# A change to a kernel

A Trainium2 kernel in Tile for eight cores. Each change is traced through the code before it is run; then its result is given, and at the end why.

## The inputs

From the reference program:

~~~python
kernel_name = 'mk_adj_preln_d2_adj_128_641b36'
def setup_float32(seed: int = 0):
    np.random.seed(seed)
    _w = jnp.asarray
    def _rec_inputs():
        import jax
        import jax.numpy as jnp
        _gk = jax.random.key(0)
        x = -0.003407 + 1.001 * jax.random.normal(jax.random.fold_in(_gk, 1), (3327, 128), jnp.float32)
        _a = jax.random.bernoulli(jax.random.fold_in(_gk, 2), 0.00961827, (3327, 3327))
        _a = jnp.logical_or(_a, jnp.swapaxes(_a, -1, -2))
        _a = jnp.logical_or(_a, jnp.eye(3327, dtype=bool))
        _af = _a.astype(jnp.float32)
        _af = _af * jax.random.uniform(jax.random.fold_in(_gk, 3), (3327, 3327), jnp.float32, 0.05, 1)
        adj = _af
        return x, adj
    x, adj = _rec_inputs()
    def _L0_gnn_setup():
        import jax, jax.numpy as jnp
        import numpy as np
        N = 1024
        IN_DIM = 128
        OUT_DIM = 128
        HEADS = 4
        def _gatv2_head(x, A_shape, w1, w2, a, Wlin):
            x1 = x @ w1
            x2 = x @ w2
            E = jax.nn.leaky_relu(x1[:, None, :] + x2[None, :, :], negative_slope=0.01)
            s = E @ a
            s = jnp.tanh(s / 8.0) * 8.0
            s = jnp.exp(s) * A_shape
            s = s / jnp.sum(s, axis=-1, keepdims=True)
            out = s @ x @ Wlin.T
            return jax.nn.leaky_relu(out, negative_slope=0.01)
        key = jax.random.key(0)
        ks = jax.random.split(key, 7)
        x = jax.random.normal(ks[0], (N, IN_DIM), dtype=jnp.float32)
        A_shape = jax.random.uniform(ks[1], (N, N), dtype=jnp.float32)
        w1 = jax.random.normal(ks[2], (HEADS, IN_DIM, OUT_DIM), dtype=jnp.float32)
        w2 = jax.random.normal(ks[3], (HEADS, IN_DIM, OUT_DIM), dtype=jnp.float32)
        a = jax.random.normal(ks[4], (HEADS, OUT_DIM), dtype=jnp.float32)
        Wlin = jax.random.normal(ks[5], (HEADS, OUT_DIM, IN_DIM), dtype=jnp.float32) * (1.0 / np.sqrt(IN_DIM))
        w = jax.random.normal(ks[6], (OUT_DIM * HEADS, OUT_DIM), dtype=jnp.float32)
        return {'x': x, 'A_shape': A_shape, 'w1': w1, 'w2': w2, 'a': a, 'Wlin': Wlin, 'w': w}
    _L0_gnn_all = _L0_gnn_setup()
    _L0_gnn_in = {k: v for k, v in _L0_gnn_all.items() if k in ('w1', 'w2', 'a', 'Wlin', 'w', )}
    del _L0_gnn_all
    def _L1_gnn_setup():
        import jax, jax.numpy as jnp
        import numpy as np
        N = 8192
        IN_DIM = 128
        OUT_DIM = 128
        EDGE_P = 0.002
        key = jax.random.key(0)
        k1, k2, k3, k4 = jax.random.split(key, 4)
        H = jax.random.normal(k1, (N, IN_DIM), dtype=jnp.float32)
        A = (jax.random.uniform(k2, (N, N)) < EDGE_P).astype(jnp.float32)
        limit = np.sqrt(6.0 / (IN_DIM + OUT_DIM)).astype(np.float32)
        W = jax.random.uniform(k3, (OUT_DIM, IN_DIM), minval=-limit, maxval=limit, dtype=jnp.float32)
        bound = 1.0 / np.sqrt(IN_DIM)
        b = jax.random.uniform(k4, (OUT_DIM,), minval=-bound, maxval=bound, dtype=jnp.float32)
        return {'H': H, 'A': A, 'W': W, 'b': b}
    _L1_gnn_all = _L1_gnn_setup()
    _L1_gnn_in = {k: v for k, v in _L1_gnn_all.items() if k in ('W', 'b', )}
    del _L1_gnn_all
    return {
        "x": x,
        "adj": adj,
        "L0_gnn_w1": _L0_gnn_in["w1"],
        "L0_gnn_w2": _L0_gnn_in["w2"],
        "L0_gnn_a": _L0_gnn_in["a"],
        "L0_gnn_Wlin": _L0_gnn_in["Wlin"],
        "L0_gnn_w": _L0_gnn_in["w"],
        "L1_gnn_W": _L1_gnn_in["W"],
        "L1_gnn_b": _L1_gnn_in["b"],
    }
def setup_inputs():
    return {k: jnp.asarray(v).astype(jnp.bfloat16) for k, v in setup_float32(0).items()}
~~~

## The kernel

This version passes the check below. Lines that stand in the diff are not repeated here, as marked.

~~~python
import numpy as np
import ml_dtypes
import concourse.bass as bass
from concourse import mybir
# ... lines 5 to 10 stand in the diff
N = 3327
D = 128
H = 4
C = 104
NB = 32
R = 416
RT = 4
# ... lines 18 to 23 stand in the diff
    ap = ap.unsqueeze(axis)
    shape = list(ap.shape)
    shape[axis] = n
    return ap.broadcast_to(shape)
def kernel(tc, ins, outs):
    nc = tc.nc
    x, adj = ins["x"], ins["adj"]
    out = outs[0]
# ... lines 32 to 146 stand in the diff
            nc.vector.tensor_copy(x1T[:, h, :], ps[:, 0:R])
            for q in range(8):
                ps = PP.tile([128, 512], F32, name="pfx")
                nc.tensor.matmul(ps[:, 0:R], w2[:, h, :], hT[:, q * R:(q + 1) * R], start=True, stop=True)
                nc.vector.tensor_copy(x2T[:, h, q * R:(q + 1) * R], ps[:, 0:R])
        with tc.For_i(0, NP, 1) as ip:
            ST = P.tile([C, NB, 128], BF, name="STf")
            with tc.For_i(0, 32, 1) as r:
                sc = PP.tile([C, H, NB], F32, name="pfs")
                th = P.tile([C, H, NB], F32, name="thf")
                for h in range(H):
                    b1 = P.tile([128, 1], F32, name="b1f")
                    nc.vector.tensor_copy(b1[:], x1T[:, h, bass.ds(ip * 32 + r, 1)])
                    z = P.tile([128, NB * C], BF, name="zf", bufs=2)
                    nc.scalar.activation(z[:], x2T[:, h, :], AF.Identity, bias=b1[:])
                    nc.vector.scalar_tensor_tensor(z[:], z[:], ALPHA, z[:], OP.mult, OP.max)
                    for b in range(NB):
                        nc.tensor.matmul(sc[:, h, b:b + 1], z[:, b * C:(b + 1) * C], aT[:, h:h + 1], start=True, stop=True)
                nc.scalar.activation(th[:], sc[:], AF.Tanh, scale=0.125)
                nc.scalar.activation(th[:], th[:], AF.Exp, scale=8.0)
                col = nc.snap((r // 16) * 64 + r % 16)
                for h in range(H):
                    nc.vector.tensor_tensor(ST[:, :, bass.ds(col + 16 * h, 1)],
                                            th[:, h, :].unsqueeze(2), AT[:, :, bass.ds(ip * 32 + r, 1)], OP.mult)
            pn = PP.tile([128, 512], F32, name="pfx")
            for b in range(NB):
# ... lines 173 to 192 stand in the diff
            nc.tensor.matmul(ps[:], wlT[:, h, :], numT[:, h, :], start=True, stop=True)
            zl = P.tile([128, R], F32, name="zl", bufs=2)
            nc.scalar.mul(zl[:], ps[:], ALPHA)
            nc.vector.tensor_tensor(lh[:, h, :], ps[:], zl[:], OP.max)
        px = PP.tile([C, RT, D], F32, name="px")
        for t in range(RT):
            for h in range(H):
                nc.tensor.matmul(px[:, t, :], lh[:, h, t * C:(t + 1) * C], wo[:, h, :], start=(h == 0), stop=(h == H - 1))
        xn = P.tile([C, RT, D], F32, name="xn")
        nc.vector.tensor_tensor(xn[:], px[:], xo[:], OP.add)
        st = P.tile([C, RT, 6], F32, name="st2")
        mv = P.tile([C, RT, 2], F32, name="mv2")
        ve = P.tile([C, RT], F32, name="ve2")
        rs = P.tile([C, RT], F32, name="rs2")
        nm = P.tile([C, RT], F32, name="nm2")
        mh = P.tile([C, RT], F32, name="mh2")
        nc.vector.memset(mh[:], -0.5)
        for t in range(RT):
            nc.vector.bn_stats(st[:, t, :], xn[:, t, :])
            nc.vector.bn_aggr(mv[:, t, :], st[:, t, :])
        nc.vector.tensor_scalar(ve[:], mv[:, :, 1], EPS, None, OP.add)
        nc.gpsimd.tensor_tensor(rs[:], ve[:], mh[:], OP.pow)
        nc.vector.scalar_tensor_tensor(nm[:], mv[:, :, 0], -1.0, rs[:], OP.mult, OP.mult)
        h2 = P.tile([C, RT, D], BF, name="h2")
        for t in range(RT):
            nc.scalar.activation(h2[:, t, :], xn[:, t, :], AF.Relu, bias=nm[:, t:t + 1], scale=rs[:, t:t + 1])
        ps = PP.tile([128, R], BF, name="pt")
        for t in range(RT):
            nc.tensor.transpose(ps[:, t * C:(t + 1) * C], h2[:, t, :], ident[0:C, 0:C])
        h2T = P.tile([128, R], BF, name="h2T")
        nc.vector.tensor_copy(h2T[:], ps[:])
        zs = P.tile([128, RT * D], BF, name="zs")
        nc.vector.memset(zs[:], 0.0)
        ph = PP.tile([C, RT, D], F32, name="px")
        for t in range(RT):
            nc.tensor.matmul(ph[:, t, :], h2T[:, t * C:(t + 1) * C], wgT[:], start=True, stop=False)
            nc.tensor.matmul(ph[:, t, :], ones[0:1, 0:C], brow[:], start=False, stop=True)
        for t in range(RT):
            nc.vector.tensor_scalar(zs[0:C, t * D:(t + 1) * D], ph[:, t, :], dinv[:, t:t + 1], None, OP.mult)
        za = P.tile([128, 8, RT * D], BF, name="za")
        with tc.collective(replica_groups=[list(range(8))], shared_outs=[za[:]], sems=1) as cc:
# ... lines 234 to 244 stand in the diff
        nc.vector.tensor_tensor(y[:], py[:], zs[0:C, :].rearrange("p (t d) -> p t d", t=RT), OP.add)
        for t in range(RT):
            nc.scalar.activation(y[:, t, :], y[:, t, :], AF.Relu, scale=dinv[:, t:t + 1])
        nc.vector.tensor_tensor(yo[0:C, :].rearrange("p (t d) -> p t d", t=RT), y[:], xn[:], OP.add)
        ya = P.tile([128, 8, RT * D], BF, name="ya")
        with tc.collective(replica_groups=[list(range(8))], shared_outs=[ya[:]], sems=1) as cc:
            (recv,) = cc.sems
            cc.remote_dma_broadcast_einops(ya[:], yo[:], remote_sem=recv, repeat="R p f -> S p R f")
            cc.wait_inc(recv, 16, acquire=[ya[:]])
        yv = ya[0:C].rearrange("p r (t d) -> p (r t) d", d=D)
        nc.sync.dma_start(out=out[0:3 * C, :].rearrange("(b p) d -> p b d", p=C), in_=yv[:, 0:3, :])
        nc.scalar.dma_start(out=out[3 * C:R - 1, :], in_=yv[0:C - 1, 3, :])
        nc.sync.dma_start(out=out[R - 1:N, :].rearrange("(b p) d -> p b d", p=C), in_=yv[:, 4:NB, :])
~~~

## The check

Each version is built for the chip and then run in the instruction-level simulator with its race detector on. The run must end, and the outputs must be finite and agree with the reference within bounds. A version can fail by a data race, a semaphore race, a deadlock, NaN or inf, wrong values, a read of memory that it has not written, or a refusal by the build. The simulator fills memory that was never written with NaN and refuses most reads of bytes that still belong to an earlier tile. Tile gives a tile its slot at its first write; tiles of one tag take their slots in the order in which the code first writes them, while other ready work may be reordered; a deadlock over slots is found when the kernel is built.

## Change 1, to the kernel above

~~~diff
--- before.py
+++ after.py
@@ -5,6 +5,7 @@
 dt = mybir.dt
 OP = mybir.AluOpType
 AF = mybir.ActivationFunctionType
+E = mybir.EngineType
 BF = dt.bfloat16
 F32 = dt.float32
 PSUM = bass.MemoryType.PSUM
@@ -18,6 +19,11 @@
 NP = 13
 EPS = 1e-5
 ALPHA = 0.01
+SEG = 13
+NSEG = 8
+CAP = 64
+NF = 56
+WX = H * D
 def input_shard_spec():
     return {}
 def bc(ap, axis, n):
@@ -32,115 +38,552 @@
     pid = nc.partition_id()
     start = nc.snap(pid * R - ((pid + 7) // 8), min_val=0, max_val=N - R)
     ident_d = nc.inline_tensor(np.eye(128).astype(ml_dtypes.bfloat16), name="ident_c")
+    wt = np.zeros((C, 248), np.float32)
+    for p in range(C):
+        wt[p, 120 + p // SEG] = 2.0 ** (p % SEG)
+    wt_d = nc.inline_tensor(wt.astype(ml_dtypes.bfloat16), name="wt_c")
+    mkd = nc.dram_tensor("mkd", [NB * NSEG, R], F32)
+    x1d = nc.dram_tensor("x1d", [R, WX], BF)
+    p1d = nc.dram_tensor("p1d", [R, NB * H], BF)
+    ljd = nc.dram_tensor("ljd", [NP, NB, 2, CAP], BF)
+    lid = nc.dram_tensor("lid", [NP, NB, 2, CAP], BF)
     with tc.tile_pool(name="keep", bufs=1) as K:
         ident = K.tile([128, 128], BF, name="ident")
-        nc.sync.dma_start(out=ident[:], in_=ident_d[:, :])
         AT = K.tile([C, NB, R], BF, name="AT")
         h1 = K.tile([C, NB, D + 2], BF, name="h1")
-        hT = K.tile([128, NB * C], BF, name="hT")
         hTo = K.tile([128, R], BF, name="hTo")
         xo = K.tile([C, RT, D], BF, name="xo")
         w1 = K.tile([128, H, D], BF, name="w1")
         w2 = K.tile([128, H, D], BF, name="w2")
         aT = K.tile([128, H], BF, name="aT")
+        a2 = K.tile([128, H, 2], BF, name="a2")
         wlT = K.tile([128, H, D], BF, name="wlT")
         wo = K.tile([128, H, D], BF, name="wo")
         wgT = K.tile([128, D], BF, name="wgT")
         brow = K.tile([1, D], BF, name="brow")
         ones = K.tile([128, 128], BF, name="ones")
+        onef = K.tile([128, 1], F32, name="onef")
         dinv = K.tile([C, RT], F32, name="dinv")
-        numN = K.tile([128, NP, D], BF, name="numN")
-        nc.vector.memset(ones[:], 1.0)
-        nc.vector.memset(h1[:, :, D:D + 2], 1.0)
-        with tc.tile_pool(name="pro", bufs=1) as P, tc.tile_pool(name="prop", bufs=2, space=PSUM) as PP:
-            xs = P.tile([C, NB + RT, D], BF, name="xs")
-            nc.sync.dma_start(out=xs[:, 0:4, :], in_=x[0:R, :].rearrange("(b p) d -> p b d", p=C))
-            nc.sync.dma_start(out=xs[:, 4:NB, :], in_=x[R - 1:N, :].rearrange("(b p) d -> p b d", p=C))
-            nc.sync.dma_start(out=xs[:, NB:, :], in_=x[bass.ds(start, R), :].rearrange("(b p) d -> p b d", p=C))
-            nc.scalar.dma_start(out=w2[:], in_=ins["L0_gnn_w2"][:, :, :].rearrange("h d f -> d h f"))
-            nc.scalar.dma_start(out=w1[:], in_=ins["L0_gnn_w1"][:, :, :].rearrange("h d f -> d h f"))
-            nc.scalar.dma_start(out=wo[:], in_=ins["L0_gnn_w"][:, :].rearrange("(h o) f -> o h f", o=D))
-            nc.scalar.dma_start(out=brow[:], in_=ins["L1_gnn_b"][:].unsqueeze(0))
-            wln = P.tile([128, H + 1, D], BF, name="wln")
-            nc.scalar.dma_start(out=wln[:, 0:H, :], in_=ins["L0_gnn_Wlin"][:, :, :].rearrange("h o d -> o h d"))
-            nc.scalar.dma_start(out=wln[:, H, :], in_=ins["L1_gnn_W"][:, :])
-            an = P.tile([H, D], BF, name="an")
-            nc.scalar.dma_start(out=an[:], in_=ins["L0_gnn_a"][:, :])
-            An = P.tile([C, RT, NB * C], BF, name="An")
-            nc.vector.memset(An[:, :, R:R + 1], 0.0)
+        nnz = K.tile([1, 1], F32, name="nnz")
+        flag = K.tile([1, 1], dt.int32, name="flag")
+        cnt = K.tile([128, 2 * 4], F32, name="cnt")
+        prow = K.tile([128, 1], F32, name="prow")
+        idk = K.tile([128, 128], F32, name="idk")
+        numT = K.tile([128, H, R], BF, name="numT")
+        with tc.tile_pool(name="xsp", bufs=1) as X, tc.tile_pool(name="lst", bufs=1) as Z:
+            XS = [[X.tile([128, 8, WX], BF, name=f"xs{v}{g}") for g in range(4)] for v in range(2)]
+            nc.vector.memset(cnt[:], 0.0)
+            PL = [X.tile([128, 2, NB, H], BF, name=f"pl{v}") for v in range(2)]
+            with tc.manual_schedule(engines={E.PE, E.Activation, E.DVE, E.Pool, E.SP}):
+                ed = Edges(tc, Z, locals())
+                with (tc.tile_pool(name="pro", bufs=1) as P,
+                      tc.tile_pool(name="prop", bufs=2, space=PSUM) as PP):
+                    prologue(tc, ins, start, P, PP, ed, locals())
+                edge_scores(tc, ed, locals())
+        fl = nc.values_load(flag[0:1, 0:1], min_val=0, max_val=1)
+        with tc.If(fl != 0):
+            dense_scores(tc, ident, AT, h1, hTo, w1, w2, aT, numT)
+        layer_tail(tc, out, ident, AT, ones, xo, wlT, wo, wgT, brow, dinv, numT)
+def prologue(tc, ins, start, P, PP, ed, v):
+    nc = tc.nc
+    x, adj = ins["x"], ins["adj"]
+    (ident, AT, h1, hTo, xo, w1, w2, aT, a2, wlT, wo, wgT, brow, ones, onef, dinv, nnz, prow, idk, XS, PL) = [
+        v[k] for k in "ident AT h1 hTo xo w1 w2 aT a2 wlT wo wgT brow ones onef dinv nnz prow idk XS PL".split()]
+    mkd, x1d, p1d = v["mkd"], v["x1d"], v["p1d"]
+    An = P.tile([C, RT, NB * C], BF, name="An")
+    nc.vector.memset(An[:, :, R:R + 1], 0.0)
+    rows = adj[bass.ds(start, R), :].rearrange("(t p) c -> p t c", p=C)
+    xs = P.tile([C, NB + RT, D], BF, name="xs")
+    wt = P.tile([C, 248], BF, name="wt")
+    nc.sync.dma_start(out=ident[:], in_=v["ident_d"][:, :])
+    nc.scalar.dma_start(out=xs[:, 4:NB, :], in_=x[R - 1:N, :].rearrange("(b p) d -> p b d", p=C))
+    nc.sync.dma_start(out=xs[:, 0:4, :], in_=x[0:R, :].rearrange("(b p) d -> p b d", p=C))
+    nc.sync.dma_start(out=An[:, :, 0:R], in_=rows[:, :, 0:R])
+    nc.scalar.dma_start(out=An[:, :, R + 1:2 * R], in_=rows[:, :, R:2 * R - 1])
+    nc.sync.dma_start(out=wt[:], in_=v["wt_d"][:, :])
+    nc.sync.dma_start(out=An[:, :, 2 * R:4 * R], in_=rows[:, :, 2 * R - 1:4 * R - 1])
+    nc.scalar.dma_start(out=xs[:, NB:, :], in_=x[bass.ds(start, R), :].rearrange("(b p) d -> p b d", p=C))
+    for q in range(2, 4):
+        nc.sync.dma_start(out=An[:, :, 2 * R * q:2 * R * (q + 1)], in_=rows[:, :, 2 * R * q - 1:2 * R * (q + 1) - 1])
+    nc.sync.dma_start(out=w1[:], in_=ins["L0_gnn_w1"][:, :, :].rearrange("h d f -> d h f"))
+    nc.sync.dma_start(out=w2[:], in_=ins["L0_gnn_w2"][:, :, :].rearrange("h d f -> d h f"))
+    an = P.tile([H, D], BF, name="an")
+    nc.sync.dma_start(out=an[:], in_=ins["L0_gnn_a"][:, :])
+    wln = P.tile([128, H + 1, D], BF, name="wln")
+    nc.sync.dma_start(out=wln[:, 0:H, :], in_=ins["L0_gnn_Wlin"][:, :, :].rearrange("h o d -> o h d"))
+    nc.sync.dma_start(out=wln[:, H, :], in_=ins["L1_gnn_W"][:, :])
+    nc.sync.dma_start(out=wo[:], in_=ins["L0_gnn_w"][:, :].rearrange("(h o) f -> o h f", o=D))
+    nc.sync.dma_start(out=brow[:], in_=ins["L1_gnn_b"][:].unsqueeze(0))
+    nc.vector.memset(ones[:], 1.0)
+    nc.vector.memset(onef[:], 1.0)
+    nc.vector.memset(h1[:, :, D:D + 2], 1.0)
+    nc.gpsimd.iota(prow[:], [[0, 1]], base=0, channel_multiplier=1, allow_small_or_imprecise_dtypes=True)
+    nc.gpsimd.iota(idk[:], [[1, 128]], base=0, channel_multiplier=0, allow_small_or_imprecise_dtypes=True)
+    nc.vector.tensor_scalar(idk[:], idk[:], float(2 ** SEG), None, OP.mult)
+    nb = NB + RT
+    st = P.tile([C, nb, 6], F32, name="st")
+    mv = P.tile([C, nb, 2], F32, name="mv")
+    rs = P.tile([C, nb], F32, name="rs")
+    ve = P.tile([C, nb], F32, name="ve")
+    nm = P.tile([C, nb], F32, name="nm")
+    mh = P.tile([C, nb], F32, name="mh")
+    ho = P.tile([C, RT, D], BF, name="ho")
+    nc.vector.memset(mh[:], -0.5)
+    chunk = [range(NB, nb)] + [range(8 * k, 8 * k + 8) for k in range(4)]
+    def stats(k):
+        r = chunk[k]
+        for b in r:
+            nc.vector.bn_stats(st[:, b, :], xs[:, b, :])
+        for b in r:
+            nc.vector.bn_aggr(mv[:, b, :], st[:, b, :])
+        e = slice(r[0], r[-1] + 1)
+        nc.vector.tensor_scalar(ve[:, e], mv[:, e, 1], EPS, None, OP.add)
+        nc.gpsimd.tensor_tensor(rs[:, e], ve[:, e], mh[:, e], OP.pow)
+    def shift(k):
+        r = chunk[k]
+        e = slice(r[0], r[-1] + 1)
+        nc.vector.scalar_tensor_tensor(nm[:, e], mv[:, e, 0], -1.0, rs[:, e], OP.mult, OP.mult)
+    def norm(b):
+        dst = h1[:, b, 0:D] if b < NB else ho[:, b - NB, :]
+        nc.scalar.activation(dst, xs[:, b, :], AF.Relu, bias=nm[:, b:b + 1], scale=rs[:, b:b + 1])
+    def norm_pool(b):
+        nc.gpsimd.tensor_scalar(h1[:, b, 0:D], xs[:, b, :], rs[:, b:b + 1], nm[:, b:b + 1], OP.mult, OP.add)
+    mks = P.tile([128, 2, R], F32, name="mks")
+    nzc = P.tile([C, 16], F32, name="nzc")
+    pm = [None]
+    mks_of = {}
+    def masks(q):
+        if q % 8 == 0:
+            pm[0] = PP.tile([128, R], F32, name="pm")
+        for k in range(2):
+            b = 2 * q + k
+            o = 120 - 8 * (b % 16)
+            nc.tensor.matmul(pm[0][:], wt[:, o:o + 128], mks_of[q][:, k, :], start=(b % 16 == 0), stop=(b % 16 == 15))
+        if q % 8 == 7:
+            half = q // 8
+            nc.vector.tensor_copy(mks[:, half, :], pm[0][:])
+            nc.sync.dma_start(out=mkd[half * 128:(half + 1) * 128, :], in_=mks[:, half, :])
+    stats(1)
+    for q in range(16):
+        ps = PP.tile([C, 2, R], BF, name="pat", tag="pt", bufs=3)
+        for k in range(2):
             for t in range(RT):
-                rows = adj[bass.ds(start + t * C, C), :]
-                nc.sync.dma_start(out=An[:, t, 0:R], in_=rows[:, 0:R])
-                nc.scalar.dma_start(out=An[:, t, R + 1:], in_=rows[:, R:N])
-            nb = NB + RT
-            st = P.tile([C, nb, 6], F32, name="st")
-            mv = P.tile([C, nb, 2], F32, name="mv")
-            rs = P.tile([C, nb], F32, name="rs")
-            ve = P.tile([C, nb], F32, name="ve")
-            nm = P.tile([C, nb], F32, name="nm")
-            mh = P.tile([C, nb], F32, name="mh")
-            nc.vector.memset(mh[:], -0.5)
-            for b in range(nb):
-                nc.vector.bn_stats(st[:, b, :], xs[:, b, :])
-                nc.vector.bn_aggr(mv[:, b, :], st[:, b, :])
-            nc.vector.tensor_scalar(ve[:], mv[:, :, 1], EPS, None, OP.add)
-            nc.gpsimd.tensor_tensor(rs[:], ve[:], mh[:], OP.pow)
-            nc.vector.scalar_tensor_tensor(nm[:], mv[:, :, 0], -1.0, rs[:], OP.mult, OP.mult)
-            ho = P.tile([C, RT, D], BF, name="ho")
-            for b in range(nb):
-                dst = h1[:, b, 0:D] if b < NB else ho[:, b - NB, :]
-                nc.vector.tensor_scalar(dst, xs[:, b, :], rs[:, b:b + 1], nm[:, b:b + 1], OP.mult, OP.add)
-            nc.vector.tensor_scalar(h1[:, :, 0:D], h1[:, :, 0:D], 0.0, None, OP.max)
-            nc.vector.tensor_scalar(ho[:], ho[:], 0.0, None, OP.max)
-            nc.vector.tensor_copy(xo[:], xs[:, NB:, :])
-            for q in range(4):
-                ps = PP.tile([128, 8 * C], BF, name="ptr")
-                for k in range(8):
-                    nc.tensor.transpose(ps[:, k * C:(k + 1) * C], h1[:, 8 * q + k, 0:D], ident[0:C, 0:C])
-                nc.scalar.copy(hT[:, 8 * q * C:8 * (q + 1) * C], ps[:])
-            ps = PP.tile([128, 8 * C], BF, name="ptr")
-            for k in range(RT):
-                nc.tensor.transpose(ps[:, k * C:(k + 1) * C], ho[:, k, :], ident[0:C, 0:C])
-            nc.scalar.copy(hTo[:], ps[:, 0:R])
-            ps = PP.tile([128, (H + 1) * D], BF, name="ptr")
-            for k in range(H + 1):
-                nc.tensor.transpose(ps[:, k * D:(k + 1) * D], wln[:, k, :], ident[:])
-            nc.scalar.copy(wlT[:], ps[:, 0:H * D])
-            nc.scalar.copy(wgT[:], ps[:, H * D:])
-            ps = PP.tile([128, H], BF, name="ptr")
-            nc.tensor.transpose(ps[:], an[:], ident[0:H, 0:H])
-            nc.scalar.copy(aT[:], ps[:])
-            for q in range(NB // 2):
-                ps = PP.tile([C, 2, R], BF, name="pat")
-                for k in range(2):
-                    for t in range(RT):
-                        b = 2 * q + k
-                        nc.tensor.transpose(ps[:, k, t * C:(t + 1) * C], An[:, t, b * C:(b + 1) * C], ident[0:C, 0:C])
-                if q % 2:
-                    nc.scalar.copy(AT[:, 2 * q:2 * q + 2, :], ps[:])
-                else:
-                    nc.vector.tensor_copy(AT[:, 2 * q:2 * q + 2, :], ps[:])
-            pd = PP.tile([C, RT], F32, name="pd")
-            for t in range(RT):
-                for b in range(NB):
-                    nc.tensor.matmul(pd[:, t:t + 1], AT[:, b, t * C:(t + 1) * C], ones[0:C, 0:1], start=(b == 0), stop=(b == NB - 1))
-            dg = P.tile([C, RT], F32, name="dg")
-            pos = P.tile([C, RT], F32, name="pos")
-            dp = P.tile([C, RT], F32, name="dp")
-            nc.vector.tensor_scalar(dg[:], pd[:], 1.0, None, OP.add)
-            nc.vector.tensor_scalar(pos[:], dg[:], 0.0, None, OP.is_gt)
-            nc.vector.tensor_tensor(dg[:], dg[:], pos[:], OP.mult)
-            nc.vector.tensor_scalar(dp[:], pos[:], -1.0, 1.0, OP.mult, OP.add)
-            nc.vector.tensor_tensor(dg[:], dg[:], dp[:], OP.add)
-            nc.gpsimd.tensor_tensor(dp[:], dg[:], mh[:, 0:RT], OP.pow)
-            nc.vector.tensor_tensor(dinv[:], dp[:], pos[:], OP.mult)
-        dense_scores(tc, AT, h1, hT, hTo, w1, w2, aT, numN)
-        layer_tail(tc, out, ident, AT, ones, xo, wlT, wo, wgT, brow, dinv, numN)
-def dense_scores(tc, AT, h1, hT, hTo, w1, w2, aT, numN):
+                b = 2 * q + k
+                nc.tensor.transpose(ps[:, k, t * C:(t + 1) * C], An[:, t, b * C:(b + 1) * C], ident[0:C, 0:C])
+        nc.scalar.copy(AT[:, 2 * q:2 * q + 2, :], ps[:])
+        mk = P.tile([C, 2, R], BF, name="mk", bufs=4)
+        mks_of[q] = mk
+        nc.vector.tensor_scalar(mk[:], AT[:, 2 * q:2 * q + 2, :], 0.0, 0.0, OP.not_equal, OP.add, accum_out=nzc[:, q:q + 1])
+        if q >= 2:
+            masks(q - 2)
+        if q == 0:
+            stats(2)
+        if q == 1:
+            shift(1)
+            stats(0)
+        if q == 3:
+            shift(2)
+            stats(3)
+        if q == 5:
+            shift(0)
+            stats(4)
+        if q == 6:
+            shift(3)
+        if q == 8:
+            shift(4)
+        if q in (7, 9, 11):
+            for b in chunk[{7: 0, 9: 1, 11: 2}[q]]:
+                norm(b)
+        if q in (9, 12):
+            for b in chunk[{9: 3, 12: 4}[q]]:
+                norm_pool(b)
+    masks(14)
+    masks(15)
+    ps = PP.tile([128, H], BF, name="ptr", tag="pt", bufs=3)
+    nc.tensor.transpose(ps[:], an[:], ident[0:H, 0:H])
+    nc.scalar.copy(aT[:], ps[:])
+    for k in range(2):
+        nc.scalar.copy(a2[:, :, k], ps[:])
+    wa = P.tile([128, 2, H], BF, name="wa")
+    pss = []
+    for u, w in enumerate((w1, w2)):
+        ps = PP.tile([128, H, D], BF, name="ptr", tag="pt", bufs=3)
+        for h in range(H):
+            nc.tensor.transpose(ps[:, h, :], w[:, h, :], ident[:])
+        wT = P.tile([128, H, D], BF, name="wT", bufs=2)
+        nc.scalar.copy(wT[:], ps[:])
+        pss.append(wT)
+    ps = PP.tile([128, 8 * C], BF, name="ptr", tag="pt", bufs=3)
+    for k in range(RT):
+        nc.tensor.transpose(ps[:, k * C:(k + 1) * C], ho[:, k, :], ident[0:C, 0:C])
+    nc.scalar.copy(hTo[:], ps[:, 0:R])
+    for u in range(2):
+        pa = PP.tile([128, H], F32, name="px2")
+        for h in range(H):
+            nc.tensor.matmul(pa[:, h:h + 1], pss[u][:, h, :], aT[:, h:h + 1], start=True, stop=True)
+        nc.scalar.mul(wa[:, u, :], pa[:], ALPHA)
+    x1 = P.tile([C, RT, WX], BF, name="x1")
+    p1 = P.tile([C, RT, NB, H], BF, name="p1")
+    for t in range(RT):
+        pw = PP.tile([C, 512], F32, name="px2")
+        nc.tensor.matmul(pw[:], hTo[:, t * C:(t + 1) * C], w1[:].rearrange("d h f -> d (h f)"), start=True, stop=True)
+        if t % 2:
+            nc.scalar.copy(x1[:, t, :], pw[:])
+        else:
+            nc.vector.tensor_copy(x1[:, t, :], pw[:])
+    nc.sync.dma_start(out=x1d[:, :].rearrange("(t p) f -> p t f", p=C), in_=x1[:])
+    pq = PP.tile([C, RT, H], F32, name="px2")
+    for t in range(RT):
+        nc.tensor.matmul(pq[:, t, :], hTo[:, t * C:(t + 1) * C], wa[:, 0, :], start=True, stop=True)
+    for t in range(RT):
+        nc.vector.tensor_copy(p1[:, t, :, :], bc(pq[:, t, :], 1, NB))
+    nc.sync.dma_start(out=p1d[:, :].rearrange("(t p) f -> p t f", p=C), in_=p1[:].rearrange("p t b h -> p t (b h)"))
+    for q in (2, 3):
+        nc.vector.tensor_scalar(h1[:, 8 * q:8 * q + 8, 0:D], h1[:, 8 * q:8 * q + 8, 0:D], 0.0, None, OP.max)
+    def nodes(q):
+        ps = PP.tile([128, 8 * C], BF, name="ptr", tag="pt", bufs=3)
+        for k in range(8):
+            nc.tensor.transpose(ps[:, k * C:(k + 1) * C], h1[:, 8 * q + k, 0:D], ident[0:C, 0:C])
+        hT = P.tile([128, 8 * C], BF, name="hTq", bufs=2)
+        nc.scalar.copy(hT[:], ps[:])
+        pl = PP.tile([C, 8, H], F32, name="pd2", bufs=1)
+        for k in range(8):
+            pw = PP.tile([C, 512], F32, name="px2")
+            nc.tensor.matmul(pw[:], hT[:, k * C:(k + 1) * C], w2[:].rearrange("d h f -> d (h f)"), start=True, stop=True)
+            if k % 2 and q == 0:
+                nc.vector.tensor_copy(XS[0][q][0:C, k, :], pw[:])
+            else:
+                nc.scalar.copy(XS[0][q][0:C, k, :], pw[:])
+            nc.tensor.matmul(pl[:, k, :], hT[:, k * C:(k + 1) * C], wa[:, 1, :], start=True, stop=True)
+        nc.sync.dma_start(out=XS[1][q][0:C, :, :], in_=XS[0][q][0:C, :, :])
+        for u in range(2):
+            nc.scalar.copy(PL[u][0:C, :, 8 * q:8 * q + 8, :], bc(pl[:], 1, 2))
+    gen = ed.compact([0], ed.load([0]), lambda shape: PP.tile(shape, BF, name="ptr", tag="pt", bufs=3))
+    nodes(0)
+    for _ in gen:
+        pass
+    for q in range(1, 4):
+        nodes(q)
+    ps = PP.tile([128, (H + 1) * D], BF, name="ptr", tag="pt", bufs=3)
+    for k in range(H + 1):
+        nc.tensor.transpose(ps[:, k * D:(k + 1) * D], wln[:, k, :], ident[:])
+    nc.scalar.copy(wlT[:].rearrange("p h d -> p (h d)"), ps[:, 0:H * D])
+    nc.scalar.copy(wgT[:], ps[:, H * D:])
+    pdeg = PP.tile([C, RT + 1], F32, name="pm")
+    for t in range(RT):
+        for b in range(NB):
+            nc.tensor.matmul(pdeg[:, t:t + 1], AT[:, b, t * C:(t + 1) * C], ones[0:C, 0:1], start=(b == 0), stop=(b == NB - 1))
+    dg = P.tile([C, RT], F32, name="dg")
+    pos = P.tile([C, RT], F32, name="pos")
+    dp = P.tile([C, RT], F32, name="dp")
+    nz1 = P.tile([C, 1], F32, name="nz1")
+    def degrees():
+        nc.vector.tensor_copy(xo[:], xs[:, NB:, :])
+        nc.vector.reduce_sum(nz1[:], nzc[:], axis=mybir.AxisListType.X)
+        pnz = PP.tile([1, 1], F32, name="pm")
+        nc.tensor.matmul(pnz[:], nz1[:], onef[0:C], start=True, stop=True)
+        nc.vector.tensor_copy(nnz[:], pnz[:])
+        nc.vector.tensor_scalar(dg[:], pdeg[:, 0:RT], 1.0, None, OP.add)
+        nc.vector.tensor_scalar(pos[:], dg[:], 0.0, None, OP.is_gt)
+        nc.vector.tensor_tensor(dg[:], dg[:], pos[:], OP.mult)
+        nc.vector.tensor_scalar(dp[:], pos[:], -1.0, 1.0, OP.mult, OP.add)
+        nc.vector.tensor_tensor(dg[:], dg[:], dp[:], OP.add)
+        nc.gpsimd.tensor_tensor(dp[:], dg[:], mh[:, 0:RT], OP.pow)
+        nc.vector.tensor_tensor(dinv[:], dp[:], pos[:], OP.mult)
+    degrees()
+class Edges:
+    def __init__(self, tc, P, v):
+        nc = self.nc = tc.nc
+        self.P = P
+        self.mkd, self.ljd, self.lid, self.ident, self.idk, self.cnt = [v[k] for k in "mkd ljd lid ident idk cnt".split()]
+        self.ioJ = P.tile([128, C], BF, name="ioJ")
+        self.ioI = P.tile([128, 16, NB], BF, name="ioI")
+        nc.gpsimd.iota(self.ioJ[:], [[1, C]], base=0, channel_multiplier=0, allow_small_or_imprecise_dtypes=True)
+        nc.gpsimd.iota(self.ioI[:], [[1, 16], [0, NB]], base=C, channel_multiplier=0, allow_small_or_imprecise_dtypes=True)
+        self.JE = P.tile([128, NP + 1, NB], F32, name="JE")
+        self.IE = P.tile([128, NP + 1, NB], BF, name="IE")
+    def load(self, tl):
+        nc = self.nc
+        mk = self.P.tile([128, len(tl), 128], F32, name="cmk%d" % len(tl))
+        for u, t in enumerate(tl):
+            np_ = min(2, NP - 2 * t) * 64
+            if np_ < 128:
+                nc.vector.memset(mk[np_:, u, :], 0.0)
+            for q in range(np_ // 64):
+                for w in range(2):
+                    a = (2 * t + q) * 32 + w * 16
+                    p0 = q * 64 + w * 32
+                    nc.sync.dma_start(out=mk[p0:p0 + 32, u, :].rearrange("p (s i) -> p s i", i=16),
+                                      in_=self.mkd[:, a:a + 16].rearrange("(b s) i -> b s i", s=NSEG))
+        return mk
+    def compact(self, tl, mk, psum):
+        nc, P = self.nc, self.P
+        n = len(tl)
+        i32 = dt.int32
+        TT, TS, STT = nc.vector.tensor_tensor, nc.vector.tensor_scalar, nc.vector.scalar_tensor_tensor
+        def T(s, shape, d=F32):
+            return P.tile([128, n] + shape, d, name=s + str(n))
+        F, CF, K2, d16, mf, p2, rem = [T(s, [NF]) for s in "F CF K2 d16 mf p2 rem".split()]
+        ki, eb = T("ki", [NF], i32), T("eb", [NF], i32)
+        Y, X2, FC = T("Y", [6, 16]), T("X2", [16]), T("FC", [CAP])
+        ky = T("ky", [128])
+        STT(ky[:], mk[:], 0.0, bc(self.idk[:], 1, n), OP.is_gt, OP.mult)
+        TT(ky[:], ky[:], mk[:], OP.add)
+        yield
+        for u in range(n):
+            for r in range(NF // 8):
+                f8 = F[:, u, 8 * r:8 * r + 8]
+                nc.vector.max(f8, ky[:, u, :])
+                if r + 1 < NF // 8:
+                    nc.vector.match_replace(ky[:, u, :], f8, ky[:, u, :], 0.0)
+                yield
+        def split(key, ki, mf, d16):
+            nc.vector.tensor_copy(ki, key)
+            TS(ki, ki, 2 ** SEG - 1, None, OP.bitwise_and)
+            nc.vector.tensor_copy(mf, ki)
+            TT(d16, key, mf, OP.subtract)
+            TS(d16, d16, 16.0 / 2 ** SEG, -126.0, OP.mult, OP.add)
+        def top(mf, d16, eb, p2, code):
+            TS(eb, mf.bitcast(i32), 23, None, OP.logical_shift_right)
+            TS(p2.bitcast(i32), mf.bitcast(i32), 0x7F800000, None, OP.bitwise_and)
+            TT(code, d16, eb, OP.add)
+            STT(code, mf, 0.0, code, OP.is_gt, OP.mult)
+        split(F[:], ki[:], mf[:], d16[:])
+        yield
+        top(mf[:], d16[:], eb[:], p2[:], CF[:])
+        yield
+        TT(rem[:], mf[:], p2[:], OP.subtract)
+        TT(K2[:], F[:], p2[:], OP.subtract)
+        STT(K2[:], rem[:], 0.0, K2[:], OP.is_gt, OP.mult)
+        yield
+        for u in range(n):
+            nc.vector.max(X2[:, u, 0:8], K2[:, u, :])
+            nc.vector.match_replace(K2[:, u, :], X2[:, u, 0:8], K2[:, u, :], 0.0)
+            nc.vector.max(X2[:, u, 8:16], K2[:, u, :])
+            yield
+        mx, dx, px = [T(s, [16]) for s in "mx dx px".split()]
+        kx, ex = T("kx", [16], i32), T("ex", [16], i32)
+        split(X2[:], kx[:], mx[:], dx[:])
+        yield
+        for lv in range(5):
+            top(mx[:], dx[:], ex[:], px[:], Y[:, :, 1 + lv, :])
+            if lv < 4:
+                TT(mx[:], mx[:], px[:], OP.subtract)
+            yield
+        nc.vector.tensor_copy(FC[:, :, 0:40], CF[:, :, 0:40])
+        nc.vector.tensor_copy(Y[:, :, 0, :], CF[:, :, 40:56])
+        yield
+        for u in range(n):
+            yv = Y[:, u].rearrange("p a b -> p (a b)")
+            for r in range(3):
+                f8 = FC[:, u, 40 + 8 * r:48 + 8 * r]
+                nc.vector.max(f8, yv)
+                if r < 2:
+                    nc.vector.match_replace(yv, f8, yv, 0.0)
+                yield
+        ci, lo, sg = [T(s, [CAP], i32) for s in "ci lo sg".split()]
+        lj, li, vd = [T(s, [CAP], BF) for s in "lj li vd".split()]
+        TS(ci[:], FC[:], 1.0, None, OP.subtract)
+        TS(lo[:], ci[:], 15, None, OP.bitwise_and)
+        TS(sg[:], ci[:], 8, None, OP.logical_shift_right)
+        STT(lj[:], sg[:], float(SEG), lo[:], OP.mult, OP.add)
+        yield
+        TS(ci[:], ci[:], 4, 15, OP.logical_shift_right, OP.bitwise_and)
+        TS(li[:], ci[:], float(C), None, OP.add)
+        for u, t in enumerate(tl):
+            for q in range(min(2, NP - 2 * t)):
+                a = 2 * t + q
+                for w in range(2):
+                    p0 = q * 64 + w * 32
+                    nc.sync.dma_start(out=self.ljd[a, :, w, :], in_=lj[p0:p0 + 32, u, :])
+                    nc.sync.dma_start(out=self.lid[a, :, w, :], in_=li[p0:p0 + 32, u, :])
+        yield
+        for u, t in enumerate(tl):
+            TS(vd[:, u, :], FC[:, u, :], 0.5, 0.0, OP.is_gt, OP.add, accum_out=self.cnt[:, t:t + 1])
+            m = min(2, NP - 2 * t)
+            for src, dst in ((lj, self.JE), (li, self.IE)):
+                pt = psum([128, 2, 2, NB])
+                for w in range(2):
+                    e = slice(64 * w, 64 * w + 64)
+                    nc.tensor.transpose(pt[e].rearrange("p q v b -> p (q v b)"), src[:, u, :], self.ident[:])
+                for w in range(2):
+                    e = slice(64 * w, 64 * w + 64)
+                    nc.vector.tensor_copy(dst[e, 2 * t:2 * t + m, :], pt[e, 0:m, w, :])
+                yield
+DVE_RELU = (5, 13)
+def edge_scores(tc, ed, v):
+    nc = tc.nc
+    (AT, h1, a2, XS, PL, x1d, p1d, ident, prow, cnt, onef, nnz, flag, numT) = [
+        v[k] for k in "AT h1 a2 XS PL x1d p1d ident prow cnt onef nnz flag numT".split()]
+    with (tc.tile_pool(name="em", bufs=1, reuse_waits="tile") as P,
+          tc.tile_pool(name="ez", bufs=2, space=PSUM) as PZ,
+          tc.tile_pool(name="eo", bufs=1, space=PSUM) as PO):
+        ev = []
+        def at(t, fn):
+            ev.append((t, len(ev), fn))
+        G = [dict() for _ in range(NP)]
+        U = 16
+        def lists(ip):
+            OH = G[ip]["OH"] = P.tile([128, NB, 2, CAP], BF, name="OH", bufs=2)
+            ohf = OH[:].rearrange("p b v s -> p (b v s)")
+            nc.sync.dma_start(out=ohf[0:C], in_=ed.ljd[ip].rearrange("b v s -> (b v s)").partition_broadcast(C))
+            nc.sync.dma_start(out=ohf[C:C + 16], in_=ed.lid[ip].rearrange("b v s -> (b v s)").partition_broadcast(16))
+        def onehot(ip):
+            ohf = G[ip]["OH"][:].rearrange("p b v s -> p (b v s)")
+            nc.vector.tensor_scalar(ohf[0:C + 16], ohf[0:C + 16], prow[0:C + 16], None, OP.is_equal)
+        def linrows(ip):
+            for w in range(2):
+                a = ip * 32 + w * 16
+                nc.sync.dma_start(out=PL[ip % 2][C:C + 16, w].rearrange("p b h -> p (b h)"), in_=p1d[a:a + 16, :])
+        def xrows(ip, g):
+            for w in range(2):
+                a = ip * 32 + w * 16
+                nc.sync.dma_start(out=XS[w][g][C:C + 16, :, :], in_=bc(x1d[a:a + 16, :], 1, 8))
+        def coljs(ip, b0, b1):
+            if b0 == 0:
+                G[ip]["OJ"] = P.tile([128, NB, 128], BF, name="OJ", bufs=2)
+            for b in range(b0, b1):
+                nc.gpsimd.tensor_scalar(G[ip]["OJ"][:, b, 0:C], ed.ioJ[:], ed.JE[:, ip, b:b + 1], None, OP.is_equal)
+        def z(ip, u):
+            g, h = u // H, u % H
+            OH = G[ip]["OH"]
+            pz = G[ip]["z", u] = PZ.tile([128, 8, 2, CAP], F32, name="pz")
+            for k in range(8):
+                for w in range(2):
+                    nc.tensor.matmul(pz[:, k, w, :], XS[w][g][0:C + 16, k, h * D:(h + 1) * D], OH[0:C + 16, 8 * g + k, w, :],
+                                     start=True, stop=True)
+        def relu(ip, u):
+            Rt = G[ip]["R", u] = P.tile([128, 8, 128], BF, name="Rt", bufs=5)
+            src = G[ip]["z", u][:].rearrange("p k v s -> p k (v s)")
+            if u in DVE_RELU:
+                nc.vector.tensor_scalar(Rt[:], src, 1.0 - ALPHA, 0.0, OP.mult, OP.max)
+            else:
+                nc.scalar.activation(Rt[:], src, AF.Relu, scale=1.0 - ALPHA)
+        def lin(ip, g):
+            if g == 0:
+                G[ip]["psc"] = PO.tile([128, NB, 2, H], F32, name="psc")
+            for k in range(8):
+                b = 8 * g + k
+                nc.tensor.matmul(G[ip]["psc"][:, b, :, :], G[ip]["OH"][0:C + 16, b].rearrange("p v s -> p (v s)"),
+                                 PL[ip % 2][0:C + 16, :, b, :], start=(b == 0), stop=False)
+        def score(ip, u):
+            g, h = u // H, u % H
+            for k in range(8):
+                b = 8 * g + k
+                nc.tensor.matmul(G[ip]["psc"][:, b, :, h], G[ip]["R", u][:, k, :], a2[:, h, :],
+                                 start=False, stop=(b == NB - 1 and h == H - 1))
+        def weights(ip):
+            th = P.tile([128, H, NB], F32, name="th", bufs=2)
+            se = G[ip]["se"] = P.tile([128, H, NB], BF, name="se", bufs=2)
+            for w in range(2):
+                e = slice(64 * w, 64 * w + 64)
+                nc.scalar.activation(th[e], G[ip]["psc"][e, :, w, :].rearrange("e b h -> e h b"), AF.Tanh, scale=0.125)
+            nc.scalar.activation(se[:], th[:], AF.Exp, scale=8.0)
+        def rowis(ip):
+            OI = G[ip]["OI"] = P.tile([128, 16, NB], BF, name="OI", bufs=2)
+            nc.vector.tensor_tensor(OI[:], bc(ed.IE[:, ip, :], 1, 16), ed.ioI[:], OP.is_equal)
+        def spread(ip):
+            T = G[ip]["T"] = P.tile([128, H, 16, NB], BF, name="T", bufs=2)
+            nc.vector.tensor_tensor(T[:], bc(G[ip]["OI"][:], 1, H), bc(G[ip]["se"][:], 2, 16), OP.mult)
+        def scat(ip, g, w):
+            Tf = G[ip]["T"][:].rearrange("e h i b -> e (h i) b")
+            e = slice(64 * w, 64 * w + 64)
+            pst = G[ip]["pst", g, w] = PO.tile([128, 8, H * 16], F32, name="pst", bufs=2)
+            for k in range(8):
+                nc.tensor.matmul(pst[:, k, :], G[ip]["OJ"][e, 8 * g + k, :], Tf[e, :, 8 * g + k], start=True, stop=True)
+        def adjm(ip, g, w):
+            if w == 0:
+                G[ip]["ST", g] = P.tile([C, 8, 2, H, 16], BF, name="ST", bufs=3)
+            a = ip * 32 + w * 16
+            nc.vector.tensor_tensor(G[ip]["ST", g][:, :, w], G[ip]["pst", g, w][0:C].rearrange("j k (h i) -> j k h i", h=H),
+                                    bc(AT[:, 8 * g:8 * g + 8, a:a + 16], 2, H), OP.mult)
+        def num(ip, g):
+            if g == 0:
+                G[ip]["pn"] = PO.tile([128, D + 1], F32, name="pn")
+            for k in range(8):
+                b = 8 * g + k
+                nc.tensor.matmul(G[ip]["pn"][:], G[ip]["ST", g][:, k].rearrange("j v h i -> j (v h i)"), h1[:, b, 0:D + 1],
+                                 start=(b == 0), stop=(b == NB - 1))
+        def quot(ip):
+            pn = G[ip]["pn"]
+            rc = P.tile([128, 1], F32, name="rc", bufs=2)
+            nN = G[ip]["nN"] = P.tile([128, D], BF, name="nN", bufs=2)
+            nc.vector.reciprocal(rc[:], pn[:, D:D + 1])
+            nc.vector.tensor_scalar(nN[:], pn[:, 0:D], rc[:], None, OP.mult)
+        def turn(ip):
+            ps = PO.tile([128, 2, H, 16], BF, name="pst", bufs=2)
+            nc.tensor.transpose(ps[:].rearrange("p v h i -> p (v h i)"), G[ip]["nN"][:], ident[:])
+            for w in range(2):
+                a = ip * 32 + w * 16
+                nc.vector.tensor_copy(numT[:, :, a:a + 16], ps[:, w])
+        def psum(shape):
+            return PO.tile(shape, BF, name="pst", bufs=2)
+        for ip in range(NP):
+            o = U * ip
+            for u in range(U):
+                at(o + u, lambda ip=ip, u=u: z(ip, u))
+                at(o + u + 0.5, lambda ip=ip, u=u: relu(ip, u))
+                at(o + u + (2.6 if u else 3.4), lambda ip=ip, u=u: score(ip, u))
+            for g in range(4):
+                at(o + 4 * g + (2.2 if g else 3.2), lambda ip=ip, g=g: lin(ip, g))
+            if ip + 1 < NP:
+                at(o + 3.7, lambda ip=ip: lists(ip + 1))
+                at(o + 3.8, lambda ip=ip: linrows(ip + 1))
+                at(o + 9.5, lambda ip=ip: onehot(ip + 1))
+                for g in range(4):
+                    at(o + 4 * g + 4.3, lambda ip=ip, g=g: xrows(ip + 1, g))
+            for b in range(0, NB, 4):
+                at(o + 4 + b * 0.4, lambda ip=ip, b=b: coljs(ip, b, b + 4))
+            at(o + 12.2, lambda ip=ip: rowis(ip))
+            n = o + U
+            at(n + 1.9, lambda ip=ip: weights(ip))
+            at(n + 3.5, lambda ip=ip: spread(ip))
+            for g in range(4):
+                for w in range(2):
+                    t = n + 5.1 + 1.2 * (2 * g + w)
+                    at(t, lambda ip=ip, g=g, w=w: scat(ip, g, w))
+                    at(t + 0.2, lambda ip=ip, g=g, w=w: adjm(ip, g, w))
+                at(n + 5.1 + 1.2 * (2 * g + 1) + 1.3, lambda ip=ip, g=g: num(ip, g))
+            at(n + 15.4, lambda ip=ip: quot(ip))
+            at(n + 17.2, lambda ip=ip: turn(ip))
+        def pieces(tl, t0, t1, count):
+            s = {}
+            def begin():
+                s["mk"] = ed.load(tl)
+                s["gen"] = ed.compact(tl, s["mk"], psum)
+            at(t0, begin)
+            for k in range(count):
+                at(t0 + 3 + (t1 - t0 - 3) * k / count, lambda: next(s["gen"], None))
+            def rest():
+                for _ in s["gen"]:
+                    pass
+            at(t1, rest)
+        pieces([1], -0.5, 18.5, 32)
+        pieces([2, 3], 19.0, 50.5, 45)
+        pieces([4, 5], 51.0, 82.5, 45)
+        pieces([6], 83.0, 120.0, 32)
+        def check():
+            vs = P.tile([128, 1], F32, name="vs")
+            nc.vector.reduce_sum(vs[:], cnt[:], axis=mybir.AxisListType.X)
+            pf = PO.tile([1, 1], F32, name="pst", bufs=2)
+            nc.tensor.matmul(pf[:], vs[:], onef[:], start=True, stop=True)
+            fd = P.tile([1, 1], F32, name="fd")
+            nc.vector.tensor_tensor(fd[:], nnz[:], pf[:], OP.not_equal)
+            nc.vector.tensor_copy(flag[:], fd[:])
+        at(130.0, check)
+        at(-1.0, lambda: (lists(0), linrows(0), [xrows(0, g) for g in range(4)], onehot(0)))
+        for _, _, fn in sorted(ev, key=lambda e: e[:2]):
+            fn()
+def dense_scores(tc, ident, AT, h1, hTo, w1, w2, aT, numT):
     nc = tc.nc
     with tc.tile_pool(name="fb", bufs=1) as P, tc.tile_pool(name="fbp", bufs=2, space=PSUM) as PP:
         x2T = P.tile([128, H, NB * C], BF, name="x2T")
         x1T = P.tile([128, H, R], F32, name="x1T")
+        hT = P.tile([128, NB * C], BF, name="hT")
+        for b in range(NB):
+            pt = PP.tile([128, C], BF, name="pft")
+            nc.tensor.transpose(pt[:], h1[:, b, 0:D], ident[0:C, 0:C])
+            nc.vector.tensor_copy(hT[:, b * C:(b + 1) * C], pt[:])
         for h in range(H):
             ps = PP.tile([128, 512], F32, name="pfx")
             nc.tensor.matmul(ps[:, 0:R], w1[:, h, :], hTo[:], start=True, stop=True)
@@ -173,20 +616,18 @@
                 nc.tensor.matmul(pn[:, 0:D + 1], ST[:, b, :], h1[:, b, 0:D + 1], start=(b == 0), stop=(b == NB - 1))
             rc = P.tile([128, 1], F32, name="rcf")
             nc.vector.reciprocal(rc[:], pn[:, D:D + 1])
-            nc.vector.tensor_scalar(numN[:, bass.ds(ip, 1), :].rearrange("p a d -> p (a d)"), pn[:, 0:D], rc[:], None, OP.mult)
-def layer_tail(tc, out, ident, AT, ones, xo, wlT, wo, wgT, brow, dinv, numN):
+            nN = P.tile([128, D], BF, name="nNf")
+            nc.vector.tensor_scalar(nN[:], pn[:, 0:D], rc[:], None, OP.mult)
+            pt = PP.tile([128, 2, H, 16], BF, name="pft")
+            nc.tensor.transpose(pt[:].rearrange("p v h i -> p (v h i)"), nN[:], ident[:])
+            for w in range(2):
+                for h in range(H):
+                    nc.vector.tensor_copy(numT[:, h, bass.ds(ip * 32 + w * 16, 16)], pt[:, w, h, :])
+def layer_tail(tc, out, ident, AT, ones, xo, wlT, wo, wgT, brow, dinv, numT):
     nc = tc.nc
     with tc.tile_pool(name="tail", bufs=1) as P, tc.tile_pool(name="tailp", bufs=2, space=PSUM) as PP:
-        numT = P.tile([128, H, R], BF, name="numT")
-        for q in range(2):
-            n = 7 if q == 0 else 6
-            ps = PP.tile([128, 7, 128], BF, name="pt")
-            for k in range(n):
-                nc.tensor.transpose(ps[:, k, :], numN[:, 7 * q + k, :], ident[:])
-            dst = numT[:, :, q * 224:q * 224 + n * 32].rearrange("d h (k v i) -> d k v h i", v=2, i=16)
-            src = ps[:, 0:n, :].rearrange("d k (v h i) -> d k v h i", v=2, h=H)
-            for v in range(2):
-                nc.vector.tensor_copy(dst[:, :, v], src[:, :, v])
+        identf = P.tile([128, 128], F32, name="identf")
+        nc.vector.tensor_copy(identf[:], ident[:])
         lh = P.tile([128, H, R], BF, name="lh")
         for h in range(H):
             ps = PP.tile([128, R], F32, name="po")
@@ -234,11 +675,14 @@
             (recv,) = cc.sems
             cc.remote_dma_broadcast_einops(za[:], zs[:], remote_sem=recv, repeat="R p f -> S p R f")
             cc.wait_inc(recv, 16, acquire=[za[:]])
+        py = PP.tile([128, R], F32, name="py")
+        for b in range(NB):
+            nc.tensor.matmul(py[:], za[0:C, b // 4, (b % 4) * D:(b % 4 + 1) * D], AT[:, b, :], start=(b == 0), stop=(b == NB - 1))
+        yT = P.tile([128, R], F32, name="yT")
+        nc.vector.tensor_copy(yT[:], py[:])
         py = PP.tile([C, RT, D], F32, name="py")
         for t in range(RT):
-            for b in range(NB):
-                nc.tensor.matmul(py[:, t, :], AT[:, b, t * C:(t + 1) * C], za[0:C, b // 4, (b % 4) * D:(b % 4 + 1) * D],
-                                 start=(b == 0), stop=(b == NB - 1))
+            nc.tensor.transpose(py[:, t, :], yT[:, t * C:(t + 1) * C], identf[:])
         y = P.tile([C, RT, D], F32, name="y")
         yo = P.tile([128, RT * D], BF, name="yo")
         nc.vector.memset(yo[:], 0.0)
~~~

### Trace

1. Hunks in order.
   - Constants: `E`, `SEG=13`, `NSEG=8`, `CAP=64`, `NF=56`, `WX=512`.
   - `kernel`: new DRAM tensors `mkd`, `x1d`, `p1d`, `ljd`, `lid`; `numN` becomes `numT`; tiles `XS`, `PL`; a manual schedule; the dense path now sits under `tc.If(fl != 0)`.
   - `prologue`: column masks by matmul into `pm`, node products into `XS`/`PL`.
   - `Edges`: compaction of masks into lists, `JE`, `IE`, `cnt`.
   - `edge_scores`: pools `em`, `ez`, `eo`; tags `OH`, `OJ`, `Rt`, `T`, `ST`, `pz`, `psc`, `pst`, `pn`.
   - `dense_scores`: builds `hT` itself and transposes into `numT`.
   - `layer_tail`: `identf`, and the aggregation goes through `yT`.

2. Mask columns. `wt[p, 120 + p // SEG]`, read at `o = 120 - 8 * (b % 16)`. For b=0, o=120 and the slice ends at 248, the tile's width; for b=15, o=0. Output row is 8*(b%16)+p//13, so `mkd` row is 8b+seg, which `"(b s) i -> b s i"` undoes. The largest mask is 8191, exact in fp32.

3. Keys. `idk` is i*8192 with i up to 127, at most 1,040,384; adding the mask stays below 2^24. `d16` becomes 16i-126, `eb` is 127+bit, so the code is 16i+bit+1. After subtracting 1, `lo` is the bit, `sg` is code>>8, the segment, and the middle nibble is the row. Does an empty slot do harm? FC=0 gives ci=-1, `sg`=16777215 and a huge `lj` that matches no column; `li` is 119, but with a zero column one-hot the scatter adds nothing.

4. Capacity. With density near 0.019 a list of 104*16 entries holds about 32 edges against 64 slots, and about 28 nonempty segments against 56. If a list overflowed, `fd` would be 1 and the dense path would rewrite `numT`. Wrong values do not follow from here.

5. PSUM in the prologue: `pt` 3, `pm` 2, `px2` 2, `pd2` 1, which makes 8 banks. In the edge phase `pz` is 8*2*64*4 = 4096 bytes, two banks times two buffers = 4; `psc` 1, `pn` 1, `pst` 2: again 8. The dense path has `pft`, `pfx`, `pfs` at two each, 6.

6. SBUF at the prologue: keep about 46 KiB, XS 64 KiB, lists about 20 KiB, `pro` about 61 KiB; near 192 KiB against roughly 208 usable. `em` is about 61 KiB and takes the room that `pro` gave back. The margin is over 5 KiB.

7. `psc` accumulation. `lin(ip,0)` at o+3.2 has start=True for b=0 only, ahead of `score(ip,0)` at o+3.4. The Trainium skill's PSUM page says such a matmul clears the bits of the whole bank in the written quadrants; M is 128, so all four. Blocks 1 to 31 then find clear bits and overwrite, and each score adds onto a set bit. For g=1, lin at o+6.2 precedes score u=4 at o+6.6. No partial sum is lost.

8. List timing. `pieces([1])` ends at 18.5; `lists(2)` is at 19.7. `[2,3]` ends at 50.5; `lists(4)` is at 51.7. `[4,5]` ends at 82.5; `lists(8)` is at 115.7. `[6]` ends at 120; `check` is at 130. Each `JE`/`IE` column has a writer before its reader.

9. Slots in issue order. `Rt` has 5 buffers and is held from u+0.5 to u+2.6 (3.4 for u=0), so about three live. `pz` has 2 and is freed by relu at u+0.5. `pst` tiles are written and evacuated in pairs 0.2 apart, and those of `compact` within one step. `pn` ends with `quot` at n+15.4, before the next `num` at n+23.6. A cycle over slots does not appear.

10. Written extents. `XS` rows 0:104 come from `nodes` or the DMA copy, rows 104:120 from `xrows`; the reads take `0:C + 16`. `OH` is loaded in 0:C and C:C+16, and also read to 120. `PL` follows the same pattern. `th`, `se`, `OI`, `T` and `Rt` are written over 128 partitions in full. For t=6, `mk[np_:, u, :]` zeroes partitions 64 to 127, so `compact` reads only written rows.

11. `OJ` is a tile of `[128, NB, 128]`. Its only writer is `nc.gpsimd.tensor_scalar(G[ip]["OJ"][:, b, 0:C], ...)`, with C=104. Its reader in `scat` is `nc.tensor.matmul(pst[:, k, :], G[ip]["OJ"][e, 8 * g + k, :], ...)`, all 128 columns as stationary operand. Who writes columns 104 to 127? There is no memset of `OJ` anywhere in `edge_scores`; `coljs` creates the tile at b0=0 and fills eight batches of four blocks, always 0:C. The last batch starts at o+4+28*0.4 = o+15.2, so all 32 blocks hold 104 written columns and 24 unwritten ones, 48 bytes per block per partition.

12. Is that read dropped or masked? First trip: ip=0, g=0, w=0 at 16+5.1 = 21.1, e=0:64, block 0, an operand 64 by 128. The matmul loads the 24 columns and writes `pst` rows 104 to 127 from them. `adjm` takes `[0:C]`, so the bad rows never reach a product, and numbers downstream would be right. The operand itself is still read whole. `em` may lie where `pro` lay, so these bytes are either never written (NaN) or an earlier tile's; both readings are faults. A middle trip (ip=6) and the last (ip=12) repeat it on the two `OJ` buffers, since no later tile writes those columns either.

13. Remaining places. The other padded products are bounded: `num` reads `ST` [C,...], all written after w=0 and w=1; `num` g=0 at n+7.6 follows `adjm(0,1)` at n+6.5. In the tail, `py` [128,R] takes `za[0:C]`, and the fp32 transpose of `yT` by `identf` matches dtypes; two `py` buffers suffice. `numT` is filled for 13*32 = 416 columns.

14. Weighing: arithmetic, banks, slots and order close. The read in step 11 is met on every schedule, at the first `scat`, before any output exists. Poison in `pst` could be named as NaN, but the read of unwritten bytes comes first. The forecast is a failure by uninitialised or stale memory in `OJ[:, :, 104:128]`.

Verdict before the run: it reads memory that it has not written, or goes out of bounds (chance of passing: 8 in 100).

### Result

The version read memory that it had not written, or went out of bounds.

~~~text
concourse.bass_interp.WorkerFailure: Worker process crashed during simulation: 1 (exit code 1), 2 (exit code 1), 3 (exit code 1), 4 (exit code 1), 5 (exit code 1), 6 (exit code 1), 7 (exit code 1), 8 (exit code 1)
Worker 1 raised RuntimeError: Attempt to read data for sbuf tensor OJ_1293 (id: 130) accessed memory that's potentially conflicting with
- xs_205 (line 96, id: 43)
(The other workers' errors are in this exception's `raised`, and on stderr.)
~~~

## Trying a fix

Step 11 names the fault: `OJ_1293` is `OJ`, whose columns 104:128 `coljs` never writes and `scat` reads; their bytes still belong to the prologue's `xs_205`. Since `adjm` takes only `[0:C]`, narrowing operand and output to C columns supplies everything needed, without widening `ioJ`.

~~~diff
--- before.py
+++ after.py
@@ -491,5 +491,5 @@
             pst = G[ip]["pst", g, w] = PO.tile([128, 8, H * 16], F32, name="pst", bufs=2)
             for k in range(8):
-                nc.tensor.matmul(pst[:, k, :], G[ip]["OJ"][e, 8 * g + k, :], Tf[e, :, 8 * g + k], start=True, stop=True)
+                nc.tensor.matmul(pst[0:C, k, :], G[ip]["OJ"][e, 8 * g + k, 0:C], Tf[e, :, 8 * g + k], start=True, stop=True)
         def adjm(ip, g, w):
             if w == 0:
~~~

The stationary operand becomes 64 by 104, exactly what `coljs` writes, and the output rows match the `[0:C]` that `adjm` reads. No tile grows, so SBUF and the 8 PSUM banks stay as they are. The first stop came around the first `scat`, so a later race, a wrong value in the lists or a fault in the changed tail could still be hidden. The recount of masks, counts and written extents found none, which favours a pass. Chance of passing: 80 in 100.

The patched version passed the check.

The run confirms the cause and that the narrower product satisfies the check; the patched version was not run on a chip. The patch cures the fault for the check: no unwritten column of `OJ` is read any more. It adds no order and gives up no part of the change. `pst` rows 104 to 127 now get nothing from `scat`, and `adjm` does not read them. The printed code shows no second place to mend.

## Why change 1 failed

The rule is the checker's: a plain matmul's operand counts as read over its whole slice, and bytes in it that still belong to an earlier tile may as a rule not be read, whatever becomes of the product. Before the change nothing here was exposed: there was no `OJ`, and the old path's `ST`, `[C, NB, 128]`, has all its columns written before its matmul reads them.

By the code a chip's results would not be harmed. The stray columns produce only `pst` rows 104 to 127, and the next user of the bank opens with `start=True` or a transpose, which overwrites.

On a chip. Only the checker objects to this; by the code and the pages no harm to the result on a chip follows (not run).

The trace in hindsight. Step 11 decided it and holds as recounted. Step 12 left open whether the bytes were never written or an earlier tile's; the message settles the second. Its phrase "on the two `OJ` buffers" is wrong for the trips it names: 0, 6 and 12 are all even, and with two buffers used in turn they fall on the same one, while the odd trips meet the fault on the other.

Step 6 rests on rounded sums. Its fit is not contradicted, since the run reached simulation. The trace named no second fault, and the patched version met none in the check.

To carry over. When a tile is allocated wider than the slice its writer fills, compare the written extent with the matmul's operand slice: columns whose products are later discarded are still read, so they need a writer or the operand must be narrowed to the written slice.
